# A change to a kernel

A Trainium2 kernel in raw Bass. Each change is traced through the code before it is run; then its result is given, and at the end why.

## The inputs

From the reference program:

~~~python
kernel_name = 'mk_macaron_d2_jaxref_r4_e44e8f'
~~~

The reference program's inputs, by name, type and shape:

~~~text
L0_attn_x: float32 [2, 2048, 256]
L0_attn_Wq: float32 [256, 256]
L0_attn_Wk: float32 [256, 256]
L0_attn_Wv: float32 [256, 256]
L0_attn_Wff: float32 [256, 256]
L0_attn_bff: float32 [256]
L0_ffn_gate_w: float32 [6, 256]
L0_ffn_gate_b: float32 [6]
L0_ffn_ew1: float32 [6, 256, 256]
L0_ffn_ew2: float32 [6, 256, 256]
L0_ffn_ew3: float32 [6, 256, 256]
L0_ffn_fc1: float32 [256, 256]
L0_ffn_fc2: float32 [256, 256]
L0_ffn_fc3: float32 [256, 256]
L1_attn_w_q: float32 [256, 256]
L1_attn_w_k: float32 [256, 256]
L1_attn_w_v: float32 [256, 256]
L1_attn_w_o: float32 [256, 256]
L1_attn_rel_emb: float32 [65, 16]
L1_ffn_wf: float32 [256, 256]
L1_ffn_uf: float32 [256, 256]
L1_ffn_bf: float32 [256]
L1_ffn_wi: float32 [256, 256]
L1_ffn_ui: float32 [256, 256]
L1_ffn_bi: float32 [256]
L1_ffn_wc: float32 [256, 256]
L1_ffn_uc: float32 [256, 256]
L1_ffn_bc: float32 [256]
L1_ffn_wo: float32 [256, 256]
L1_ffn_uo: float32 [256, 256]
L1_ffn_bo: float32 [256]
L1_ffn_in_c: float32 [256]
~~~

## The kernel

This version passes the check below. Parts that the changes do not touch are left out, as marked.

~~~python
from contextlib import ExitStack
import numpy as np
import concourse.bass as bass
from concourse import mybir
ALU = mybir.AluOpType
ACT = mybir.ActivationFunctionType
F32 = mybir.dt.float32
BF16 = mybir.dt.bfloat16
F32R = mybir.dt.float32r
AX_X = mybir.AxisListType.X
P = 128
D = 256
C = D // P
NB, S = 2, 2048
TOK = NB * S
TT = TOK // P
BLK = 512
# ... lines 18 to 21 left out
H, DH = 16, 16
HC = P // DH
EPS = 1e-5
class Core:
# ... lines 26 to 33 left out
    def free_semaphores(self):
        nums = sorted(s.num for s in self.taken)
        first = [n for n in nums if n - 1 not in nums]
        after = [n + 1 for n in nums if n + 1 not in nums]
        with self.nc.Block() as block:
            @block.sync
            def _(sp):
                for lo, hi in zip(first, after):
                    sp.sem_clear(range(lo, hi))
# ... lines 43 to 45 left out
def alloc(nc, ctx, io):
    k = Core(nc, io)
    def sb(name, shape, dt=F32):
        return ctx.enter_context(nc.sbuf_tensor(name, shape, dt))
# ... lines 50 to 55 left out
    k.psum = ctx.enter_context(nc.psum_tensor("psum", [P, 8, BLK], F32))
    return k
def alloc_scratch(k, ctx):
    n = k.scratch = k.scratch + 1
    def sb(name, shape):
        return ctx.enter_context(k.nc.sbuf_tensor(f"{name}{n}", shape, F32))
# ... lines 62 to 111 left out
def looped(eng, blocks, body):
    with eng.Fori(0, blocks // 2 - 1) as it:
        for half in range(2):
            body(it * 2 + half, half, False)
    for half in range(2):
        body(blocks - 2 + half, half, half == 1)
def looped_after_first(eng, blocks, first, body):
    first()
    body(1, 1, False)
    with eng.Fori(1, blocks // 2 - 1) as it:
        for half in range(2):
            body(it * 2 + half, half, False)
    for half in range(2):
        body(blocks - 2 + half, half, half == 1)
def looped_ahead(eng, blocks, body):
    with eng.Fori(0, blocks // 2 - 1) as it:
        for half in range(2):
            body(it * 2 + half, half, 2)
    for half in range(2):
        body(blocks - 2 + half, half, 1 - half)
def straight(eng, blocks, body):
    for n in range(blocks):
        body(n, n % 2, n == blocks - 1)
def straight_ahead(eng, blocks, body):
    for n in range(blocks):
        body(n, n % 2, min(blocks - 1 - n, 2))
# ... lines 138 to 159 left out
def moe_stage(k, ctx, run, ret):
# ... lines 161 to 163 left out
    with ExitStack() as local:
        def sb(name, shape, dt=F32):
            return local.enter_context(nc.sbuf_tensor(f"moe{run}_{name}", shape, dt))
# ... lines 167 to 169 left out
        w_parts = [sb(f"w_{x}", [P, 3, NW], F32R) for x in ("hi", "lo")]
# ... lines 171 to 180 left out
        gw = [sb(f"gw_{x}", [P, C, E], F32R) for x in ("hi", "lo")]
        gb = sb("gb", [E, 1])
        pT = sb("pT", [P, 2, BLK])
        xg = ret.ring[:, :, :, :].rearrange("p (r a) b d -> p r (a b) d", r=4)
# ... lines 185 to 204 left out
        both = sb("both", [P, 2, TB])
# ... lines 206 to 209 left out
        more = sb("more", [P, E, NBLK])
        nblk = sb("nblk", [P, E])
        prior = sb("prior", [P, E, E])
        first = sb("first", [P, E])
# ... lines 214 to 275 left out
        with nc.Block() as block:
# ... lines 277 to 325 left out
            def _(pool):
                nc.gpsimd.memset(zero[:, :], 0).then_inc(cleared, 1)
                nc.gpsimd.memset(pT[:, :, :], 0.0).then_inc(cleared, 1)
# ... lines 329 to 360 left out
            def _(pe):
# ... lines 362 to 386 left out
                def gate_transpose(n):
                    pe.wait_ge(pt_ready, n + 1)
                    for t in range(TB):
                        last = nc.tensor.transpose(k.psum[:, 7, t * P:(t + 1) * P], pT[:, n % 2, t * P:(t + 1) * P], k.ident[:, :])
# ... lines 391 to 485 left out
            def _(act):
# ... lines 487 to 490 left out
                def chance(n):
                    act.wait_ge(gate_ready, n + 1)
                    nc.scalar.activation(pT[0:E, n % 2, :], k.psum[0:E, 6, :], ACT.Sigmoid, bias=gb[:, 0:1]).then_inc(pt_ready, 1)
# ... lines 494 to 517 left out
                def out(b, pair):
                    act.wait_ge(dn_ready, 2 * (NBLK + b) + pair + 1)
                    if b >= 2 and pair == 0:
                        act.wait_ge(s_y[b % 2], 16 * (b // 2))
                    nc.scalar.copy(ybuf[:, b % 2, 2 * pair:2 * pair + 2, :].rearrange("p t d -> p (t d)"),
                                   k.psum[:, 4 + pair, :]).then_inc(y_copied, 1)
# ... lines 524 to 567 left out
            def _(dve):
# ... lines 569 to 640 left out
                def schedule():
                    dve.wait_ge(pos_free, NBLK)
                    nc.vector.tensor_tensor(more[:, :, :], cnt[:, :].unsqueeze(2).to_broadcast([P, E, NBLK]), j_tab,
                                            ALU.is_gt).then_inc(p_dve, 1)
                    dve.wait_ge(p_dve, 1)
                    nc.vector.reduce_sum(nblk[:, :], more[:, :, :], AX_X).then_inc(p_dve, 1)
# ... lines 647 to 650 left out
                    nc.vector.reduce_sum(first[:, :], prior[:, :, :], AX_X).then_inc(p_dve, 1)
                    dve.wait_ge(p_dve, 4)
                    start = first[:, 1:E].unsqueeze(1).to_broadcast([P, NX, E - 1])
                    nc.vector.tensor_tensor(total[:, :], first[:, E - 1:E], nblk[:, E - 1:E], ALU.add)
# ... lines 655 to 669 left out
                def address():
                    dve.wait_ge(p_dve, 4)
                    nc.vector.scalar_tensor_tensor(shift[:, :], first[:, :], float(BLK), e_off[:, 0, :],
# ... lines 673 to 786 left out
NH = NB * H
KT = S // P
QB = S // BLK
REL = 32
# ... lines 791 to 795 left out
VP = 32
# ... lines 797 to 814 left out
class Returns:
    def __init__(self, k, ctx, run, order):
        def sb(name, shape, dt=F32):
            return ctx.enter_context(k.nc.sbuf_tensor(f"ret{run}_{name}", shape, dt))
# ... lines 819 to 821 left out
        self.ring = sb("ring", [P, 8, 2, D])
    def pool_bring(self, pool, first, count):
        k = self.k
        for i in range(first, first + count):
# ... lines 826 to 828 left out
            for s in range(2):
                pool.indirect_dma_start(
                    out=self.ring[:, i % 8, s, :], out_offset=None, in_=k.YS[:, :],
                    in_offset=bass.IndirectOffsetOnAxis(ap=self.back[:, s, g:g + 1], axis=0)).then_inc(k.back[i % 8], 16)
    def dve_add(self, dve, first, count):
        k, nc = self.k, self.k.nc
        for i in range(first, first + count):
            dve.wait_ge(k.back[i % 8], 32 * (self.run * TT // 8 + i // 8 + 1))
            g = self.order[i]
            nc.vector.scalar_tensor_tensor(k.X[:, g, :], self.ring[:, i % 8, 0, :], self.wgt[:, 0, g:g + 1], k.X[:, g, :],
                                           ALU.mult, ALU.add).then_inc(k.added_half, 1)
        for i in range(first, first + count):
            dve.wait_ge(k.added_half, self.run * TT + i + 1)
            g = self.order[i]
            nc.vector.scalar_tensor_tensor(k.X[:, g, :], self.ring[:, i % 8, 1, :], self.wgt[:, 1, g:g + 1], k.X[:, g, :],
                                           ALU.mult, ALU.add).then_inc(k.added, 1)
def alloc_attention(k, ctx):
    k.ND = dram(k, "out_heads", (NH * DH, S))
    k.DD = dram(k, "denominators", (NH, S))
    k.RD = dram(k, "reciprocals", (NH, S))
    k.QC = [dram(k, f"rot_parts{m}", (2, NH, 2, HALF, S)) for m in range(2)]
    k.MD = dram(k, "row_tops", (NH, P, KT))
    k.TD = dram(k, "rel_scores", (NH, P, KT, REL))
    k.BB = dram(k, "bias_tiles", (NH * P * BIAS_ROW + 1,))
    k.OD = dram(k, "causal_heads", (NH, VP, S))
    k.CD = dram(k, "band_compact", (NH, P, KT, REL))
# ... lines 855 to 857 left out
    k.PB = dram(k, "band_scores", (NH * KT, P * SKEW + 4))
LENT = 2 * (KT + 1) * P // D
def qkv_causal_stage(k, ctx, V):
    nc, io = k.nc, k.io
    sem = lambda name: k.semaphore(f"qkvc_{name}")
    with ExitStack() as local:
        def sb(name, shape, dt=F32):
            return local.enter_context(nc.sbuf_tensor(f"qkvc_{name}", shape, dt))
# ... lines 866 to 868 left out
        w_parts = [sb(f"w_{x}", [P, NW], F32R) for x in ("hi", "lo")]
        W = [v[:, :].rearrange("p (k c f) -> p k c f", k=3, c=C) for v in w_parts]
        x_parts = [sb(f"x_{x}", [P, 2, C, BLK], F32R) for x in ("hi", "lo")]
# ... lines 872 to 879 left out
        band_parts = [sb(f"band_{x}", [P, 2, HC * REL], F32R) for x in ("hi", "lo")]
# ... lines 881 to 897 left out
        NU = 4
        W_DMAS = 5
        with nc.Block() as block:
# ... lines 901 to 956 left out
            def _(pe):
                def transpose(n, half, first=False):
                    pe.wait_ge(ln.xn, n + 1)
                    if first:
# ... lines 961 to 1115 left out
WIDE = 2 * BLK
AHEAD = 11
ROW_AT = 2
def alloc_full_attention(k, ctx):
    k.QF = [dram(k, f"qk_split{m}", (2, NH * DH, S)) for m in range(2)]
class FullHeads:
    def __init__(self, k, ctx):
        nc = k.nc
        self.q_sb = ctx.enter_context(nc.sbuf_tensor("full_q", [P, 4, S], F32R))
        self.k_sb = ctx.enter_context(nc.sbuf_tensor("full_k", [P, 4, S], F32R))
        self.vh = ctx.enter_context(nc.sbuf_tensor("full_vh", [P, 2, KT, VP], F32))
        self.ones = nc.alloc_semaphore(name="full_ones")
        self.qk_loaded = [nc.alloc_semaphore(name=f"full_qk_loaded{q}") for q in range(4)]
# ... lines 1129 to 1135 left out
def qkv_full_stage(k, ctx, V, F, ret):
    nc, io = k.nc, k.io
    sem = lambda name: k.semaphore(f"qkvf_{name}")
    with ExitStack() as local:
        def sb(name, shape, dt=F32):
            return local.enter_context(nc.sbuf_tensor(f"qkvf_{name}", shape, dt))
        NW = 3 * C * D
        w_in = sb("w_in", [P, NW])
        w_parts = [sb(f"w_{x}", [P, NW], F32R) for x in ("hi", "lo")]
        W = [v[:, :].rearrange("p (k c f) -> p k c f", k=3, c=C) for v in w_parts]
        x_parts = [sb(f"x_{x}", [P, 2, C, BLK], F32R) for x in ("hi", "lo")]
# ... lines 1147 to 1158 left out
        NU = 4
        with nc.Block() as block:
            @block.sync
            def _(sp):
# ... lines 1163 to 1170 left out
                with sp.Fori(0, NBLK) as n:
# ... lines 1172 to 1181 left out
            def _(pool):
# ... lines 1183 to 1195 left out
                nc.gpsimd.memset(F.vh[:, :, :, DH:DH + 1], 1.0)
                nc.gpsimd.memset(F.vh[:, :, :, DH + 1:VP], 0.0)
# ... lines 1198 to 1296 left out
                    if left > 1:
                        ret.dve_add(dve, (n + 2) * TB, TB)
                        dve.wait_ge(k.added, ret.run * TT + (n + 3) * TB)
                        ln.dve_stats(dve, n + 2, half, (n + 2) * TB)
                    rest(n, 2)
                    rest(n, 3)
                    if left > 1:
                        ln.dve_apply(dve, n + 2, half, (n + 2) * TB)
                straight_ahead(dve, NBLK, blockwise)
def full_heads_loop(eng, body):
    with eng.Fori(0, NH // 8 - 1) as it:
        for x in range(8):
# ... lines 1309 to 1314 stand in the diff
    with ExitStack() as local:
        def sb(name, shape, dt=F32):
            return local.enter_context(nc.sbuf_tensor(f"full_{name}", shape, dt))
        q_sb, k_sb, vh, qk_loaded = F.q_sb, F.k_sb, F.vh, F.qk_loaded
        pT = sb("probs", [P, 4, S])
        osb = sb("out", [P, 2, BLK])
        mx = sb("tops", [P, 2, KT, 2])
        mm = sb("top", [P, 2, KT])
        rows = sb("rows", [KT, 2, P], F32R)
        negI = sb("negident", [P, P])
        rec = sb("recip", [H * QB, BLK])
        NQ = QB
        NS = KT * NQ
# ... lines 1328 to 1331 left out
        PC = NS
# ... lines 1333 to 1336 left out
        p_ready = sem("p_ready")
        pv_done = sem("pv_done")
# ... lines 1339 to 1343 left out
        vh_ready = sem("vh_ready")
        o_free = sem("o_free")
# ... lines 1346 to 1358 left out
        with nc.Block() as block:
            @block.sync
            def _(sp):
                def load(i, q):
                    sp.wait_ge(pv_done, i * KT + KT)
# ... lines 1364 to 1370 left out
                def store(j, r):
                    sp.wait_ge(o_free, 1 + j + 1)
# ... lines 1373 to 1381 left out
                def body(i, q):
                    load(i + 3, (q + 3) % 4)
                    store(i - 1, (q + 1) % 2)
                    row_load(i + 1, (q + 1) % 4)
                with sp.Fori(0, NH // 4 - 1) as it:
                    for q in (1, 2, 3, 4):
                        body(it * 4 + q, q % 4)
                for i in range(NH - 3, NH):
                    store(i - 1, (i - 1) % 2)
                    if i + 1 < NH:
                        row_load(i + 1, (i + 1) % 4)
                for r in range(2):
                    sp.wait_ge(o_stored[r], 16 * (1 + 2 * QB * (NH // 2 - 2)))
# ... lines 1395 to 1397 left out
                store(NH - 1, (NH - 1) % 2)
                sp.wait_ge(s_rec, 32)
                for r in range(2):
                    sp.wait_ge(o_stored[r], 16 * (1 + 2 * QB * NH // 2))
            @block.gpsimd
            def _(pool):
                def body(i, q, left):
                    pool.wait_ge(pv_done, PVC + (i - 1) * KT)
                    src = V[:, bass.ds(i // H, 1), bass.ds(i % H, 1), :, :].rearrange("p a b t d -> p (a b t) d")
                    nc.gpsimd.tensor_copy(vh[:, q % 2, :, 0:DH], src).then_inc(vh_ready, 1)
                full_heads_loop(pool, body)
            @block.tensor
            def _(pe):
                def score(i, q, kt, n):
                    u = kt * NQ + n
                    b = bank(q, u)
                    if u >= FULL_BANKS:
                        pe.wait_ge(p_ready, PC + i * NS + u + 1 - FULL_BANKS)
                    else:
                        former = max(v for v in range(NS) if bank((q + 3) % 4, v) == b)
                        pe.wait_ge(p_ready, PC - NS + i * NS + former + 1)
                    if u == 0:
                        pe.wait_ge(row_loaded[q], 32 * (i // 4 + 1 + q // 3))
                    base = TILE_ROWS * ((n + 1) % 2)
# ... lines 1422 to 1437 stand in the diff
                        pe.wait_ge(qk_loaded[q], 16 * LOADS * (i // 4 + 1))
                    if p - 2 == ROW_AT:
                        pe.wait_ge(row_done, i + 1)
                    elif p >= 2:
                        pe.wait_ge(m_free, 2 + i * NF + far_of(p - 2) + 1)
                    else:
                        pe.wait_ge(m_free, 2 + (i - 1) * NF + far_of(SEG + p - 2) + 1)
                    t, b = u // 2, slot(q, p)
                    for c in range(2):
                        at = slice(TILE_ROWS * c, TILE_ROWS * c + PARTS_ROWS)
                        lo = (u % 2) * WIDE + c * BLK
                        last = nc.tensor.matmul(k.psum[:, b + c, :], q_sb[at, q, t * P:(t + 1) * P],
                                                k_sb[at, q, lo:lo + BLK], start=True, stop=True)
                    last.then_inc(m_ready, 1)
                def row(i, q):
                    pe.wait_ge(mm_ready, i + 1)
                    pe.wait_ge(m_free, 2 + i * NF + NF)
                    nc.tensor.matmul(k.psum[0:KT, slot((q + 1) % 4, ROW_AT), 0:P], mm[:, q % 2, :], negI[:, :],
                                     start=True, stop=True).then_inc(row_ready, 1)
                pe.wait_ge(const, 1)
                for p in range(SEG):
                    if p != ROW_AT:
                        far(0, 0, p)
                for p in range(AHEAD):
                    if p != ROW_AT:
                        far(1, 1, p)
                    else:
# ... lines 1465 to 1487 stand in the diff
                act.sem_inc(o_free, 1)
                act.sem_inc(row_done, 1)
                def exps(i, q, kt, units):
                    if units[0] == 0:
                        act.wait_ge(pv_done, PVC + i * KT + kt - 3)
                    for n in units:
                        u = kt * NQ + n
                        act.wait_ge(s_ready, i * NS + u + 1)
                        nc.scalar.activation(pT[:, kt % 4, n * BLK:(n + 1) * BLK], k.psum[:, bank(q, u), :],
                                             ACT.Exp).then_inc(p_ready, 1)
                def row(i, q):
                    act.wait_ge(row_ready, i + 1)
                    nc.scalar.copy(rows[:, q % 2, :], k.psum[0:KT, slot((q + 1) % 4, ROW_AT), 0:P]).then_inc(row_done, 1)
                def out(i, r):
                    act.wait_ge(pv_done, PVC + (i + 1) * KT)
                    act.wait_ge(o_stored[r], 16 * (1 + 2 * QB * (i // 2)))
# ... lines 1504 to 1520 stand in the diff
                dve.sem_inc(m_free, 2)
                nc.vector.tensor_scalar(negI[:, :], k.ident[:, :], -1.0, None, ALU.mult).then_inc(const, 1)
                def far(i, q, p):
                    u = far_of(p)
                    dve.wait_ge(m_ready, i * NF + u + 1)
                    b = slot(q, p)
                    src = k.psum[:, b:b + 2, :].rearrange("p b n -> p (b n)")
                    nc.vector.reduce_max(mx[:, q % 2, u // 2, u % 2:u % 2 + 1], src, AX_X).then_inc(m_free, 1)
                def top(i, q, first=False):
                    dve.wait_ge(m_free, 2 + (i + 1) * NF)
                    if not first:
                        dve.wait_ge(row_done, i)
                    nc.vector.reduce_max(mm[:, q % 2, :], mx[:, q % 2, :, :], AX_X).then_inc(mm_ready, 1)
                for p in range(SEG):
                    if p != ROW_AT:
                        far(0, 0, p)
                for p in range(AHEAD):
                    if p == 1:
                        top(0, 0, True)
                    if p != ROW_AT:
                        far(1, 1, p)
                def body(i, q, left):
                    for ahead, h, p in segment(q, left):
                        if p == 1 and ahead == 2:
                            top(i + 1, (q + 1) % 4)
                        far(i + ahead, h, p)
                    if left == 1:
                        top(i + 1, (q + 1) % 4)
                full_heads_loop(dve, body)
                dve.wait_ge(s_rec, 16)
                nc.vector.reciprocal(rec[:, :], rec[:, :]).then_inc(inverted, 1)
NSTEP = KT // 2
LEAD = 12
def strip_units(kt):
    return [(kt, max(kt, lo), lo + TB) for lo in range(0, KT, TB) if lo + TB > kt]
def unit_bias(unit):
    kt, lo, hi = unit
    return [(t, t == kt) for t in (kt, kt + 1) if lo <= t < hi]
def step_units(n):
    both = strip_units(n) + strip_units(KT - 1 - n)
    return [u for u in both if unit_bias(u)] + [u for u in both if not unit_bias(u)]
def step_maxima(n):
    small, large = n, KT - 1 - n
    far = lambda t: max(t * P - REL, 0)
    first = min(far(large), WIDE)
    rest = [(large, first, far(large), 1)] if far(large) > first else []
    rest += [(small, 0, far(small), 0)] if far(small) else []
    rest.sort(key=lambda x: x[1] - x[2])
    at, second = 0, []
    for t, lo, hi, entry in rest:
        second.append((t, lo, hi, at, entry))
        at = BLK if hi - lo <= BLK else hi - lo
    return [("far", [(large, 0, first, 0, 0)]), ("far", second), ("band", (small, large))]
def bank_runs(pieces):
    out = []
    for t, lo, hi, off, _ in pieces:
        while lo < hi:
            end = min(hi, lo + BLK - off % BLK)
            out.append((t, lo, end, off // BLK, off % BLK))
            off, lo = off + end - lo, end
    return out
def heads_causal_stage(k, ctx, V):
    nc, io = k.nc, k.io
    sem = lambda name: k.semaphore(f"causal_{name}")
    with ExitStack() as local:
        def sb(name, shape, dt=F32):
            return local.enter_context(nc.sbuf_tensor(f"causal_{name}", shape, dt))
        q_sb = sb("q", [P, 4, S], F32R)
        k_sb = sb("k", [P, 4, S], F32R)
        bt = sb("bias", [P, 4, KT, BAND], F32R)
        bh = sb("bias_hi", [P, KT, P], F32R)
        identR = sb("ident", [P, P], F32R)
        pT = k.X[:, 0:LENT, :].rearrange("p a d -> p (a d)").rearrange("p (r t c) -> p r t c", r=2, c=P)
        vh = sb("vh", [P, 2, KT, VP])
# ... lines 1595 to 1607 left out
        NU = 5
        NS = NSTEP * NU
# ... lines 1610 to 1613 left out
        PC = NS
        UNITS = [step_units(n) for n in range(NSTEP)]
        MAXIMA = [u for n in range(NSTEP) for u in step_maxima(n)]
        assert all(len(u) == NU for u in UNITS)
# ... lines 1618 to 1630 left out
        p_ready = sem("p_ready")
        pv_done = sem("pv_done")
# ... lines 1633 to 1638 left out
        vh_ready = sem("vh_ready")
        o_free = sem("o_free")
# ... lines 1641 to 1649 left out
        def place(n, t, kt):
            return t + 1 if kt == n else t - kt
# ... lines 1652 to 1662 left out
        with nc.Block() as block:
            @block.sync
            def _(sp):
# ... lines 1666 to 1669 left out
                def skew(i, part):
                    sp.wait_ge(spread_done, 2 * i + part + 1)
                    lines = k.BB[1:1 + NH * P * BIAS_ROW].rearrange("(h p x) -> h p x", h=NH, p=P)
                    dst = lines[bass.ds(i, 1), :, part * HALF_ROW:(part + 1) * HALF_ROW + part].rearrange("a p x -> (a p) x")
                    sp.dma_start(dst, skew_rows[:, 0:HALF_ROW + part]).then_inc(skewed, 16)
                def load_bias(i, q):
                    heads = k.BB[0:NH * P * BIAS_ROW].rearrange("(h x) -> h x", h=NH)
# ... lines 1677 to 1693 left out
                def store(j):
                    sp.wait_ge(o_free, 1 + j + 1)
                    for b in range(QB):
                        dst = k.OD[bass.ds(j, 1), :, :].rearrange("a r (m b n) -> (a r) m b n", b=QB, n=P)[:, :, b, :]
                        src = osb[VP * b:VP * (b + 1), :].rearrange("r (m n) -> r m n", n=P)
# ... lines 1699 to 1738 left out
                def body(i, q, left):
                    store(i - 1)
                    if left > 2:
                        sp.wait_ge(pv_done, (i + 3) * NSTEP + NSTEP)
                        load(i + 3, (q + 3) % 4)
                    if left > 3:
                        skew(i + 4, 0)
                    if left > 2:
                        sp.wait_ge(skewed, 32 * (i + 4))
                    if left:
                        row_load(i + 1, (q + 1) % 4)
                    if left > 2:
                        load_bias(i + 3, (q + 3) % 4)
                    if left > 3:
                        skew(i + 4, 1)
                    if left > 4:
                        load_rel(i + 5)
                with sp.Fori(0, NH // 4 - 2) as it:
                    for q in (1, 2, 3, 4):
                        body(it * 4 + q, q % 4, 5)
                for i in range(NH - 7, NH):
                    body(i, i % 4, NH - 1 - i)
                store(NH - 1)
                sp.wait_ge(pv_done, PVC + NH * NSTEP)
                sp.dma_start(k.X[:, 0:LENT, :], k.XL[:, :, :]).then_inc(k.x_back, 16)
                sp.wait_ge(o_stored, 16 * QB * (NH + 1))
                for r in range(2):
                    sp.wait_ge(mm_stored[r], 16 * (1 + NH // 2))
            @block.gpsimd
            def _(pool):
# ... lines 1769 to 1771 left out
                def gather(i, q):
                    pool.wait_ge(pv_done, PVC + (i - 1) * NSTEP)
                    src = V[:, bass.ds(i // H, 1), bass.ds(i % H, 1), :, :].rearrange("p a b t d -> p (a b t) d")
                    nc.gpsimd.tensor_copy(vh[:, q % 2, :, 0:DH], src).then_inc(vh_ready, 1)
# ... lines 1776 to 1794 left out
                def body(i, q, left):
                    if left:
                        gather(i + 1, (q + 1) % 4)
                    compact_band(i, q)
                    for ahead, h, p in segment(q, left):
                        if far_of(p) % 3 == 2:
                            store_band(i + ahead, far_of(p) // 3)
                full_heads_loop(pool, body)
                for n in range(NSTEP):
                    pool.wait_ge(band_stored[n], 16 * NH)
            @block.tensor
            def _(pe):
                def score(i, q, n, x):
                    u = n * NU + x
                    kt, lo, hi = UNITS[n][x]
                    b = bank(q, u)
                    if u >= FULL_BANKS:
                        pe.wait_ge(p_ready, PC + i * NS + u + 1 - FULL_BANKS)
                    else:
                        former = max(v for v in range(NS) if bank((q + 3) % 4, v) == b)
                        pe.wait_ge(p_ready, PC - NS + i * NS + former + 1)
                    if u == 0:
                        pe.wait_ge(row_loaded[q], 32 * (i // 4 + 1 + q // 3))
                    base = TILE_ROWS * SIDE[x]
                    at = slice(base, base + PARTS_ROWS + 1)
                    biased = len(unit_bias(UNITS[n][x])) > 0
                    last = nc.tensor.matmul(k.psum[:, b, 0:(hi - lo) * P], k_sb[at, q, kt * P:(kt + 1) * P],
                                            q_sb[at, q, lo * P:hi * P], start=True, stop=not biased, skip_group_check=True)
                    if not biased:
                        last.then_inc(s_ready, 1)
                def bias(q, n, x):
                    kt, lo, hi = UNITS[n][x]
                    b = bank(q, n * NU + x)
                    for t, diagonal in unit_bias(UNITS[n][x]):
                        at = (t - lo) * P
                        if diagonal:
                            for part in (bh[:, t, :], bt[:, q, t, REL:BAND]):
                                last = nc.tensor.matmul(k.psum[:, b, at:at + P], part, identR[:, :],
                                                        start=False, stop=True, skip_group_check=True)
                        else:
                            last = nc.tensor.matmul(k.psum[P - REL:P, b, at:at + REL], bt[:, q, t, 0:REL].bitcast(F32),
                                                    k.ident[:, 0:REL], start=False, stop=True, skip_group_check=True)
                    if unit_bias(UNITS[n][x]):
                        last.then_inc(s_ready, 1)
                def weighted(i, q, n):
                    pe.wait_ge(p_ready, PC + i * NS + (n + 1) * NU)
                    if n == 0:
                        pe.wait_ge(vh_ready, i + 1)
                        pe.wait_ge(o_free, i + 1)
                    for kt in (n, KT - 1 - n):
                        for j in range(QB):
                            tiles = range(kt + (j - kt) % QB, KT, QB)
                            if not tiles:
                                continue
                            first = place(n, tiles[0], kt)
                            last = nc.tensor.matmul(k.psum[32 * j:32 * j + VP, 7, tiles[0] // QB * P:BLK], vh[:, q % 2, kt, :],
                                                    pT[:, n % 2, first:first + QB * (len(tiles) - 1) + 1:QB, :],
                                                    start=(kt == 0), stop=(kt == KT // 2), skip_group_check=True)
                    last.then_inc(pv_done, 1)
                def far(i, q, p):
                    u = far_of(p)
                    if u == 0:
                        pe.wait_ge(qk_loaded[q], 16 * LOADS * (i // 4 + 1))
                    if p - 2 == ROW_AT:
                        pe.wait_ge(row_done, i + 1)
                    elif p >= 2:
                        pe.wait_ge(m_free, 2 + i * NF + far_of(p - 2) + 1)
                    else:
                        pe.wait_ge(m_free, 2 + (i - 1) * NF + far_of(SEG + p - 2) + 1)
                    b = slot(q, p)
                    kind, pieces = MAXIMA[u]
                    if kind == "far":
                        runs = bank_runs(pieces)
                        for t, lo, hi, side, at0 in (runs if u % 3 else runs[::-1]):
                            at = slice(TILE_ROWS * side, TILE_ROWS * side + PARTS_ROWS)
                            last = nc.tensor.matmul(k.psum[:, b + side, at0:at0 + hi - lo], q_sb[at, q, t * P:(t + 1) * P],
                                                    k_sb[at, q, lo:hi], start=True, stop=True)
                    else:
                        for side, t in ((1, pieces[1]), (0, pieces[0])):
                            c0 = 0 if t else REL
                            at = slice(TILE_ROWS * side, TILE_ROWS * side + PARTS_ROWS)
                            last = nc.tensor.matmul(k.psum[:, b + side, c0:BAND], q_sb[at, q, t * P:(t + 1) * P],
                                                    k_sb[at, q, t * P - REL + c0:(t + 1) * P], start=True, stop=True)
                    last.then_inc(m_ready, 1)
# ... lines 1879 to 1882 left out
                def open_step(i, q, n):
                    pe.wait_ge(bias_lo, i * NSTEP + n + 1)
                    score(i, q, n, 0)
                pe.wait_ge(const, 4)
                for p in range(SEG):
                    if p != ROW_AT:
                        far(0, 0, p)
                for p in range(LEAD):
                    if p != ROW_AT:
                        far(1, 1, p)
                    else:
                        row(0, 0)
                open_step(0, 0, 0)
                bias(0, 0, 0)
                for x in (1, 2):
                    score(0, 0, 0, x)
                    bias(0, 0, x)
                def body(i, q, left):
                    ring = segment(q, left)
                    for n in range(NSTEP):
                        maxima = ring[3 * n:3 * n + 3]
                        score(i, q, n, 3)
                        score(i, q, n, 4)
                        after = (i, q, n + 1) if n + 1 < NSTEP else (i + 1, (q + 1) % 4, 0)
# ... lines 1907 to 1923 stand in the diff
                full_heads_loop(pe, body)
            @block.scalar
            def _(act):
                act.sem_inc(p_ready, PC)
                act.sem_inc(o_free, 1)
                act.sem_inc(row_done, 1)
                def exps(i, q, n, units):
                    if units[0] == 0:
                        act.wait_ge(pv_done, PVC + i * NSTEP + n - 1)
                    for x in units:
                        u = n * NU + x
                        kt, lo, hi = UNITS[n][x]
                        first = place(n, lo, kt)
                        act.wait_ge(s_ready, i * NS + u + 1)
                        dst = pT[:, n % 2, first:first + hi - lo, :].rearrange("p t c -> p (t c)")
                        nc.scalar.activation(dst, k.psum[:, bank(q, u), 0:(hi - lo) * P], ACT.Exp).then_inc(p_ready, 1)
# ... lines 1940 to 1942 left out
                def out(i):
                    act.wait_ge(pv_done, PVC + (i + 1) * NSTEP)
                    act.wait_ge(o_stored, 16 * QB * (i + 1))
                    nc.scalar.copy(osb[:, :], k.psum[:, 7, :]).then_inc(o_free, 1)
                row(0, 0)
                exps(0, 0, 0, (0, 1, 2))
                def body(i, q, left):
                    for n in range(NSTEP):
                        if left and n == ROW_STEP + 1:
                            act.wait_ge(row_loaded[(q + 3) % 4], 32 * ((i + 3) // 4 + (q + 3) % 4 // 3))
                            row(i + 1, (q + 1) % 4)
                        exps(i, q, n, (3, 4))
                        if n + 1 < NSTEP:
                            exps(i, q, n + 1, (0, 1, 2))
                    if left:
                        exps(i + 1, (q + 1) % 4, 0, (0, 1, 2))
                    out(i)
                full_heads_loop(act, body)
            @block.vector
            def _(dve):
                dve.sem_inc(pv_done, PVC)
# ... lines 1964 to 1966 left out
                nc.vector.memset(vh[:, :, :, DH + 1:VP], 0.0)
                nc.vector.memset(vh[:, :, :, DH:DH + 1], 1.0).then_inc(const, 1)
# ... lines 1969 to 1977 left out
                def upper(i, q, n):
                    dve.wait_ge(pv_done, PVC + (i - 1) * NSTEP + n + 1)
# ... lines 1980 to 1988 left out
                def far(i, q, p, first=False):
# ... lines 1990 to 1993 left out
                    if kind == "far":
                        both = k.psum[:, b:b + 2, :].rearrange("p b n -> p (b n)")
                        for t, lo, hi, off, entry in pieces:
                            last = nc.vector.reduce_max(mx[:, r, t, entry:entry + 1], both[:, off:off + hi - lo], AX_X)
                    else:
# ... lines 1999 to 2003 left out
                        elif not first:
# ... lines 2005 to 2015 left out
                def tops(i, q, first=False):
# ... lines 2017 to 2020 left out
                    if not first:
# ... lines 2022 to 2037 left out
                for p in range(SEG):
                    if p != ROW_AT:
                        far(0, 0, p, True)
# ... lines 2041 to 2043 left out
                for p in range(LEAD):
                    if p == 1:
                        tops(0, 0, True)
                    if p != ROW_AT:
                        far(1, 1, p)
# ... lines 2049 to 2053 left out
                def body(i, q, left):
                    more = not isinstance(i, int) or i + 4 < NH
                    for at, (ahead, h, p) in enumerate(segment(q, left)):
                        if p == 1 and ahead == 2:
                            tops(i + 1, (q + 1) % 4)
                        far(i + ahead, h, p)
                        if at % 3 == 1 and (left or at < 6):
                            upper(*split_of(i, q, at // 3))
                        if at % 3 == 2 and (left or at < 6):
                            lower(*split_of(i, q, at // 3))
                        if at in (11, 20) and more:
                            spread(i + 4, at // 20)
                    if left == 1:
                        tops(i + 1, (q + 1) % 4)
                        for n in range(len(segment(q, left)) // 3, NSTEP):
                            upper(*split_of(i, q, n))
                            lower(*split_of(i, q, n))
                    if left == 0:
                        for n in range(2):
                            upper(*split_of(i, q, n))
                            lower(*split_of(i, q, n))
                full_heads_loop(dve, body)
# ... lines 2076 to 2078 left out
def full_attention(k, ctx, ret):
    alloc_full_attention(k, ctx)
    with ExitStack() as local:
        V = local.enter_context(k.nc.sbuf_tensor("full_values", [P, NB, H, KT, DH], F32))
        F = FullHeads(k, local)
# ... lines 2084 to 2090 left out
def project_full_stage(k, ctx):
# ... lines 2092 to 2103 left out
    bias = take(D)
# ... lines 2105 to 2112 left out
    with nc.Block() as block:
        @block.sync
        def _(sp):
            wv = io["attn0_w"].rearrange("p (k x) -> p k x", x=C * D)
            sp.dma_start(big[:, 0:C * D], wv[:, 3, :]).then_inc(s_w, 16)
            sp.dma_start(bias, io["bff"][0:1, :].to_broadcast([P, D])).then_inc(s_w, 16)
# ... lines 2119 to 2135 left out
            with sp.Fori(NBLK // 4, NBLK // 2) as it:
                for half in range(2):
                    load(it * 2 + half, half)
# ... lines 2139 to 2155 left out
        def _(dve):
# ... lines 2157 to 2161 left out
            def blockwise(n, half, last):
# ... lines 2163 to 2167 left out
                for pair in range(2):
                    tiles = k.X[:, bass.ds(n * TB + 2 * pair, 2), :]
                    nc.vector.tensor_tensor(tiles, tiles, bias.unsqueeze(1).to_broadcast([P, 2, D]),
# ... lines 2171 to 2176 left out
def project_causal_stage(k, ctx):
    nc, io = k.nc, k.io
    sem = lambda name: k.semaphore(f"proj1_{name}")
    with ExitStack() as local:
        def sb(name, shape, dt=F32):
            return local.enter_context(nc.sbuf_tensor(f"proj1_{name}", shape, dt))
# ... lines 2183 to 2191 left out
        tops = sb("tops", [P, NH, KT])
# ... lines 2193 to 2208 left out
        with nc.Block() as block:
            @block.sync
            def _(sp):
# ... lines 2212 to 2242 left out
                for q in range(4):
                    sp.wait_ge(k.compacted[q], 16 * NH // 4)
                with sp.Fori(1, NBLK // 2) as it:
                    for half in range(2):
                        band(it * 2 + half, half)
                        load(it * 2 + half, half)
# ... lines 2249 to 2269 left out
                def out(n, half):
                    pe.wait_ge(o_ready, 2 * C + (n + 1) * C)
                    for pair in range(2):
                        pe.wait_ge(y_free, n * 2 + pair + 1)
                        for t2 in range(2):
                            t = 2 * pair + t2
                            for c in range(C):
                                last = nc.tensor.matmul(k.psum[:, 4 + pair, t2 * D:(t2 + 1) * D],
                                                        o[:, half, c, t * P:(t + 1) * P], w[:, c, :],
                                                        start=(c == 0), stop=(c == C - 1))
                        last.then_inc(y_ready, 1)
# ... lines 2281 to 2362 left out
def lstm_stage(k, ctx, run, ret):
# ... lines 2364 to 2382 left out
    NU = 3 * C
# ... lines 2384 to 2397 left out
    with nc.Block() as block:
# ... lines 2399 to 2423 left out
        def _(pe):
            def transposes(n, first=False):
                for i in range(NT):
# ... lines 2427 to 2429 left out
                    if i == 0 and not first:
# ... lines 2431 to 2442 left out
            transposes(0, first=True)
# ... lines 2444 to 2484 left out
        def _(act):
# ... lines 2486 to 2493 left out
            def blockwise(n, r, last):
                for s in range(2):
                    bias = b if s else b0
                    for u in range(NU):
                        g, m = u // C, u % C
                        act.wait_ge(g_ready, n * 2 * NU + s * NU + u + 1)
                        nc.scalar.activation(gates[:, s, g, m, :], k.psum[:, u, :],
                                             ACT.Tanh if g == 2 else ACT.Sigmoid,
                                             bias=bias[:, g, m:m + 1]).then_inc(g_done, 1)
# ... lines 2503 to 2660 left out
~~~

## The check

Each version is built for the chip and then run in the instruction-level simulator with its race detector on. The run must end, and the outputs must be finite and agree with the reference within bounds. A version can fail by a data race, a semaphore race, a deadlock, NaN or inf, wrong values, a read of memory that it has not written, or a refusal by the build. The simulator fills memory that was never written with NaN and refuses most reads of bytes that still belong to an earlier tile.

## Change 1, to the kernel above

~~~diff
--- before.py
+++ after.py
@@ -1309,6 +1309,13 @@
             body(it * 8 + x, x % 4, 2)
     for x in range(8):
         body(NH - 8 + x, x % 4, min(7 - x, 2))
+def full_heads_loop_late(eng, first, body):
+    first()
+    with eng.Fori(0, NH // 8 - 1) as it:
+        for x in range(1, 9):
+            body(it * 8 + x, x % 4, 2)
+    for x in range(1, 8):
+        body(NH - 8 + x, x % 4, min(7 - x, 2))
 def heads_full_stage(k, ctx, V, F):
     nc, io = k.nc, k.io
     sem = lambda name: k.semaphore(f"full_{name}")
@@ -1422,16 +1429,21 @@
                     at = slice(base, base + PARTS_ROWS + 1)
                     nc.tensor.matmul(k.psum[:, b, :], k_sb[at, q, kt * P:(kt + 1) * P],
                                      q_sb[at, q, n * BLK:(n + 1) * BLK], start=True, stop=True).then_inc(s_ready, 1)
-                def weighted(i, q, kt):
-                    pe.wait_ge(p_ready, PC + i * NS + (kt + 1) * NQ)
-                    if kt == 0:
-                        pe.wait_ge(vh_ready, i + 1)
-                        pe.wait_ge(o_free, i + 1)
+                def weighted(i, q, kt, half):
+                    if half == 0:
+                        pe.wait_ge(p_ready, PC + i * NS + (kt + 1) * NQ)
+                        if kt == 0:
+                            pe.wait_ge(vh_ready, i + 1)
+                            pe.wait_ge(o_free, i + 1)
+                    if kt == 0 and half == 1:
+                        return
+                    lo, hi = (0, BLK) if kt == 0 else (half * (BLK // 2), (half + 1) * (BLK // 2))
                     for j in range(NQ):
-                        last = nc.tensor.matmul(k.psum[32 * j:32 * j + VP, 7, :], vh[:, q % 2, kt, :],
-                                                pT[:, kt % 4, j * BLK:(j + 1) * BLK],
+                        last = nc.tensor.matmul(k.psum[32 * j:32 * j + VP, 7, lo:hi], vh[:, q % 2, kt, :],
+                                                pT[:, kt % 4, j * BLK + lo:j * BLK + hi],
                                                 start=(kt == 0), stop=(kt == KT - 1), skip_group_check=True)
-                    last.then_inc(pv_done, 1)
+                    if kt == 0 or half == 1:
+                        last.then_inc(pv_done, 1)
                 def far(i, q, p):
                     u = far_of(p)
                     if u == 0:
@@ -1465,23 +1477,33 @@
                         row(0, 0)
                 for n in range(3):
                     score(0, 0, 0, n)
-                def body(i, q, left):
+                def body(i, q, left, first=False):
                     ring = segment(q, left)
                     for kt in range(KT):
-                        score(i, q, kt, 3)
+                        former = (i, q, kt - 1) if kt > 0 else (i - 1, (q + 3) % 4, KT - 1)
                         after = (i, q, kt + 1) if kt + 1 < KT else (i + 1, (q + 1) % 4, 0)
                         more = kt + 1 < KT or left
+                        delayed = kt > 0 or not first
+                        maxima = ring[2 * kt:2 * kt + 2]
+                        score(i, q, kt, 3)
                         if more:
                             score(*after, 0)
-                        for ahead, h, p in ring[2 * kt:2 * kt + 2]:
+                        if delayed:
+                            weighted(*former, 0)
+                        for ahead, h, p in maxima[:1]:
                             far(i + ahead, h, p)
                         if more:
                             score(*after, 1)
                             score(*after, 2)
-                        weighted(i, q, kt)
+                        if delayed:
+                            weighted(*former, 1)
+                        for ahead, h, p in maxima[1:]:
+                            far(i + ahead, h, p)
                         if left and kt == ROW_KT:
                             row(i + 1, (q + 1) % 4)
-                full_heads_loop(pe, body)
+                full_heads_loop_late(pe, lambda: body(0, 0, 2, True), body)
+                for half in range(2):
+                    weighted(NH - 1, (NH - 1) % 4, KT - 1, half)
             @block.scalar
             def _(act):
                 act.sem_inc(p_ready, PC)
@@ -1504,17 +1526,22 @@
                     nc.scalar.copy(osb[:, r, :], k.psum[:, 7, :]).then_inc(o_free, 1)
                 row(0, 0)
                 exps(0, 0, 0, (0, 1, 2))
-                def body(i, q, left):
+                def body(i, q, left, first=False):
                     exps(i, q, 0, (3,))
                     for kt in range(1, KT):
-                        exps(i, q, kt, range(NQ))
+                        if kt == 1 and not first:
+                            exps(i, q, kt, (0, 1))
+                            out(i - 1, (q + 1) % 2)
+                            exps(i, q, kt, (2, 3))
+                        else:
+                            exps(i, q, kt, range(NQ))
                         if left and kt == ROW_KT + 1:
                             act.wait_ge(row_loaded[(q + 3) % 4], 32 * ((i + 3) // 4 + (q + 3) % 4 // 3))
                             row(i + 1, (q + 1) % 4)
                     if left:
                         exps(i + 1, (q + 1) % 4, 0, (0, 1, 2))
-                    out(i, q % 2)
-                full_heads_loop(act, body)
+                full_heads_loop_late(act, lambda: body(0, 0, 2, True), body)
+                out(NH - 1, (NH - 1) % 2)
             @block.vector
             def _(dve):
                 dve.sem_inc(pv_done, PVC)
@@ -1907,17 +1934,19 @@
                         more = n + 1 < NSTEP or left
                         if more:
                             open_step(*after)
-                        for ahead, h, p in maxima[:2]:
+                        for ahead, h, p in maxima[:1]:
                             far(i + ahead, h, p)
                         if more:
                             bias(*after[1:], 0)
+                        for ahead, h, p in maxima[1:2]:
+                            far(i + ahead, h, p)
+                        if more:
                             score(*after, 1)
+                            score(*after, 2)
                             bias(*after[1:], 1)
-                            score(*after, 2)
+                            bias(*after[1:], 2)
                         for ahead, h, p in maxima[2:]:
                             far(i + ahead, h, p)
-                        if more:
-                            bias(*after[1:], 2)
                         weighted(i, q, n)
                         if left and n == ROW_STEP:
                             row(i + 1, (q + 1) % 4)
~~~

### Trace

1. The hunks in order.
 - Hunk 1 adds `full_heads_loop_late`: head 0 through `first()`, then x from 1 to 8, then a tail of 7.
 - Hunk 2 splits `weighted` of the full heads into two column halves of PSUM bank 7, with pT slot kt % 4; it touches `pv_done`, `o_free`, `vh_ready`.
 - Hunk 3 delays `weighted` by one kt in the PE body, crossing heads, and interleaves the `far` calls.
 - Hunk 4 moves `out(i - 1)` into ACT's kt == 1 of head i (`osb`, `o_free`).
 - Hunk 5, in the causal heads' PE body, moves one `far`, hoists `score(*after, 2)` above `bias(*after[1:], 1)` and moves bias 2 up; it touches the score banks and `s_ready`.

2. Loop coverage. H = 16 and NB = 2 give NH = 32. `first()` is head 0; `Fori(0, 3)` with x = 1..8 gives 1..24; the tail `NH - 8 + x` gives 25..31. The slot x % 4 equals head % 4 throughout, and `left` is 2 up to head 29, then 1, then 0, as in `full_heads_loop`. Each head is visited once.

3. The halves in bank 7. KT = 16, NQ = 4. At kt = 0, `lo, hi` is (0, 512) and `start=(kt == 0)`: one full-width write per quadrant `32 * j`. The Trainium skill's PSUM page says that first_mm clears the bank on the quadrants written, and that later matmuls add where the bit is set. Half-width writes at kt = 1..15 therefore add in all 512 columns. The increment comes once per kt: at kt = 0 in half 0 (half 1 returns early), otherwise in half 1. The matmuls of half 0 are earlier in PE order, and matmuls complete in program order, so `pv_done` still means the whole kt.

4. Could the delay let ACT overwrite `pT`? `exps` waits `PVC + i * KT + kt - 3`, which is completion of kt - 4, the former owner of slot kt % 4. That count comes from the delayed `weighted` itself, so the slot is protected. Deadlock is the other side: exps(kt) needs weighted(kt - 4), which PE issues in iteration kt - 3. It is always already issued, so this closes.

5. The head boundary. In body(i), kt = 0, PE issues weighted(i - 1, 15). At kt = 1 it calls weighted(i, 0), which waits `o_free` i + 1, that is, 1 plus i calls of out. ACT runs out(i - 1) after exps(i, 1, (0, 1)). Those units were scored in body(i) kt = 0, by `score(*after, 0)` and `score(*after, 1)`. out(i - 1) waits `PVC + i * KT`, all of head i - 1, issued at kt = 0. Before weighted(i, 0, 0), PE passes scores u = 7 and 8. Three scores lead at the start, so if FULL_BANKS is 3 these need exps of units 4 and 5, exactly (1, 0) and (1, 1), done before out. FULL_BANKS is in left-out lines. No cycle shows.

6. SP and Pool. `load(i + 3)` waits head i - 1's `pv_done` if PVC is 4 * KT (its definition is left out). `store(i - 1)` waits out(i - 1), reached at kt = 1 of head i; `row_load(i + 1)` follows and is needed only for the first score of head i + 1, at the end of body(i). Pool's `body` waits two heads back before overwriting vh slot q % 2, and the delayed `weighted(*former)` uses (q + 3) % 4 for it. `out(i - 1, (q + 1) % 2)` picks the parity of i - 1. The final `weighted(NH - 1, ..., KT - 1, half)` and `out(NH - 1)` close the last head. The `far` calls keep their order against DVE's, and `row` still comes after both of its iteration's calls. Hunks 1 to 4 hold.

7. Hunk 5, the issue order for the next step. Before: open_step (score 0), far, far, bias 0, score 1, bias 1, score 2, far, bias 2. After: score 0, far, bias 0, far, score 1, score 2, bias 1, bias 2, far. The question is whether `s_ready` still counts units in order. `score` has `if not biased: last.then_inc(s_ready, 1)`, while a biased unit increments at the end of `bias`. The count stays in unit order only if no unbiased unit 2 is scored ahead of a biased unit 1.

8. Which units are biased. TB = BLK / P = 4. For n = 1, `strip_units(1)` gives (1,1,4), (1,4,8), (1,8,12), (1,12,16), and `strip_units(14)` gives (14,14,16). `unit_bias` looks for t in (kt, kt + 1): (1,1,4) holds 1 and 2, (14,14,16) holds 14 and 15, the others none. `step_units` puts biased units first, so x = 0 is (1,1,4), x = 1 is (14,14,16), and x = 2 is (1,4,8), unbiased. In general kt gives two biased units only when kt % 4 == 3 and kt < 15. Steps 3, 4 and 7 therefore have three biased units; steps 0, 1, 2, 5 and 6 have two, with x = 2 unbiased.

9. The count by hand, head 0, body n = 0, after = (0, 0, 1). Units 0..4 of n = 0 give `s_ready` = 5. bias 0 of n = 1 makes it 6 (unit u = 5). score 1 (u = 6) is biased and does not increment. score 2 (u = 7) is unbiased and makes it 7. Only then are the two `diagonal` bias matmuls and the band one of unit 6 issued, the last of them making it 8.
 ACT for u = 6 runs `act.wait_ge(s_ready, i * NS + u + 1)` = 7. The increment of score 2 meets it, so ACT's Exp reads `k.psum[:, bank(q, u), 0:(hi - lo) * P]` of unit 6 while PE's bias matmuls into that same bank are still to come or running.

10. Does another wait order them? `exps` has only the `pv_done` wait at units[0] == 0, which concerns the pT slot. `bias` contains no wait at all, so PE does not hold back for ACT either. Nothing orders ACT's read against PE's accumulating writes to unit 6's bank. The same page warns that a TensorE write beside a ScalarE read in one bank and quadrant is a collision. In the former order bias 1 preceded score 2, and the count 7 came from the bias.

11. Weighing. The full-heads part closes. The causal part has an unordered read and write of one PSUM bank, present in five of eight steps of every head; the prologue of head 0 alone is safe, since it finishes each bias before the next score. All `s_ready` increments are by PE in program order, so the increment meeting the wait is fixed, which speaks against a semaphore race. Missing bias would also give wrong values, but the race detector meets the unordered accesses first. The forecast is a data race on the PSUM bank of unit 1 in the causal heads.

Verdict before the run: it fails with a data race (chance of passing: 4 in 100).

### Result

The version failed with a data race.

~~~text
PsumBankConflict: PSUM bank conflict (core 0): Activation READ(psum) and the earlier PE WRITE(psum) both use PSUM bank 4, partitions 0-31, and nothing orders them: the earlier instruction is PE instruction #13423 and engine Activation is only synchronized with PE instructions through #13421.
Prior Instruction I-30707 :  PE Matmult out=[dt.float32@psum_set+2048:[[4096, 128], [1, 128]]] in=[dt.float32r@causal_ident_set:[[128, 128], [1, 128]], dt.float32r@causal_bias_set+2272:[[10240, 128], [1, 128]]] start_tensor_calc=False stop_tensor_calc=True tile_size=(128, 128) tile_position=(0, 0) 
Current Instruction I-36405 : ACT Activation wait:S[causal_s_ready]>=R[Activation_tmp_36402] out=[dt.float32@X_set+2176:[[8192, 128], [1, 256]]] in=[dt.float32@psum_set+2048:[[4096, 128], [1, 256]], 0, 1, 0] func=ActivationFunctionType.Exp  update:S[causal_p_ready]++1
~~~

## Trying a fix

Step 9 found this. Bank 4, 256 columns and bias offset 2272 (14 * 160 + 32) fit unit (14, 14, 16): PE #13423 is its second diagonal matmul, and #13421 likely the hoisted `score(*after, 2)`. Finishing bias 1 before score 2 restores the count; the prologue already does so.

~~~diff
--- before.py
+++ after.py
@@ -1943,6 +1943,6 @@
                         if more:
                             score(*after, 1)
+                            bias(*after[1:], 1)
                             score(*after, 2)
-                            bias(*after[1:], 1)
                             bias(*after[1:], 2)
                         for ahead, h, p in maxima[2:]:
~~~

With bias 1 ahead of score 2, each unit's increment of `s_ready` again follows its own last matmul, in unit order, whether or not unit 2 is biased. The moved `far` calls and the early bias 2 stay; their relative order is unchanged and `bias` has no wait, so no new cycle appears. The remaining risk is a fault in the delayed `weighted` of the full heads, which rests partly on left-out constants. Chance of passing: 91 in 100.

The patched version passed the check.

The pass confirms that bias 1 before score 2 removes the conflict in the simulator, and no second fault showed; the patched version was not run on a chip. The patch cures the fault. It gives up the hoist of `score(*after, 2)` above bias 1, also in steps 3, 4 and 7, where unit 2 is biased and the hoist was harmless.

## Why change 1 failed

A wait for a count protects a unit only if the increment that completes the count comes with that unit's last write or after it; this comes from the code's `s_ready` waits. Before the change, bias 1 ended unit 1 before score 2 could increment. The Trainium skill's PSUM page has a PE write and a ScalarE read on one bank and quadrant collide on the chip when both come at the same time, with error 1004 and mostly wrong data for the reader.

The trace in hindsight. The forecast of the trace was right, and steps 8 and 9 decided it. Step 6 has a false word: it says `row_load(i + 1)` is needed only for the first score of head i + 1, but ACT also waits for it on `row_loaded` in body(i + 2), before its `row` call; that wait comes later, so the step's conclusion stands.

Step 5 rested on left-out lines ("if FULL_BANKS is 3"), as did step 6 ("if PVC is 4 * KT"). The patched version keeps the full-heads hunks, so its pass shows, for the simulator only, that this part closes; it does not show the two values. Step 11's count of five steps in every head holds from head 1 on: step 0 of head 0 is done safely in the prologue, as that step itself says, so head 0 has four exposed steps.

To carry over. When instructions that increment one shared semaphore are reordered, list which instruction increments for each unit, conditional increments included, and check that the increment that completes each counted wait still comes with its unit's last write or after it, or that another wait orders the two.
